# A change to a kernel

A Trainium2 kernel in raw Bass. Each change is traced through the code before it is run; then its result is given, and at the end why.

## The inputs

From the reference program:

~~~python
kernel_name = 'mk_conv_attn_hybrid_d2_conv_nchw128_r2_04ec46'
~~~

The reference program's inputs, by name, type and shape:

~~~text
x: float32 [8, 64, 32, 32]
L0_conv_offset_w: float32 [18, 64, 3, 3]
L0_conv_offset_b: float32 [18]
L0_conv_weight: float32 [64, 64, 3, 3]
L0_conv_bias: float32 [64]
L1_attn_w_q: float32 [1024, 64]
L1_attn_w_k: float32 [1024, 64]
L1_attn_w_v: float32 [1024, 64]
L1_attn_w_o: float32 [64, 1024]
L1_ffn_sigma: float32 [16]
L1_ffn_phi: float32 [2048, 16]
L1_ffn_M_u: float32 [4, 3, 64, 64]
L1_ffn_M_phi_plus: float32 [4, 16, 64, 64]
L1_ffn_M_phi_minus: float32 [4, 16, 64, 64]
L1_ffn_log_weights: float32 [4]
L1_ffn_gumbel: float32 [4]
~~~

## The kernel

This version passes the check below. Parts that the changes do not touch are left out, as marked.

~~~python
from contextlib import ExitStack
import numpy as np
import concourse.bass as bass
from concourse import mybir
F32 = mybir.dt.float32
BF16 = mybir.dt.bfloat16
F32R = mybir.dt.float32r
I32 = mybir.dt.int32
ALU = mybir.AluOpType
ACT = mybir.ActivationFunctionType
AX = mybir.AxisListType
P = 128
B, C, H, W = 8, 64, 32, 32
S = H * W
G = B // 2
NT = S // P
K2 = 9
HP = H + 2
PIX = HP * HP
NCH = -(-PIX // P)
FRONT = HP + 1
HEADS, E = 16, 64
NPAIR = HEADS // 2
# ... lines 24 to 36 left out
FIRST = 10
# ... lines 38 to 41 left out
class Chain:
    def __init__(self, eng, sem, base=0):
        self.eng, self.sem, self.base, self.n = eng, sem, base, 0
    def __call__(self, ins):
        self.n += 1
        ins.then_inc(self.sem, 1)
        self.eng.wait_ge(self.sem, self.base + self.n)
# ... lines 49 to 60 left out
def front_stage(nc, m, d):
    with ExitStack() as ctx:
# ... lines 63 to 78 left out
        at = sb("at", [P, NT, 2, K2, 2])
# ... lines 80 to 100 left out
        half = sb("half", [P, K2, 2, C])
# ... lines 102 to 109 left out
        xn = sb("xn", [P, 2, C])
        xT = sb("xT", [P, 2, P], F32R)
        xt = sb("xt", [P, 2, C])
# ... lines 113 to 120 left out
        psA = psXA[:, 2 * P:2 * P + 2 * G]
# ... lines 122 to 125 left out
        s_zero = sem("zero")
        s_dve = sem("dve")
# ... lines 128 to 133 left out
        s_conv = sem("conv")
# ... lines 135 to 139 left out
        s_table = sem("table")
# ... lines 141 to 154 left out
        s_xn = sem("xn")
# ... lines 156 to 175 left out
        with nc.Block() as block:
            @block.vector
            def _(dve):
                dve.memset(offw[:, :, :], 0.0).then_inc(s_zero, 1)
                dve.memset(offb[:, :], 0.0).then_inc(s_zero, 1)
                dve.memset(zrow[:, :], 0.0).then_inc(s_zero, 1)
                dve.memset(m.IDX[:, B * NT:TILES, :], 0).then_inc(s_zero, 1)
                dve.memset(m.Wc[:, B * NT:TILES, :, :], 0.0).then_inc(s_zero, 1)
                dve.memset(smpT[:, :, 4, :], 1.0).then_inc(s_zero, 1)
                dve.memset(xt[:, :, 0:1], 1.0).then_inc(s_zero, 1)
# ... lines 186 to 194 left out
            def _(pool):
                pool.memset(xpad[:, :, :, :], 0.0).then_inc(s_zero, 1)
                pool.memset(m.T[:, 0, :, :], 0.0).then_inc(s_zero, 1)
        with nc.Block() as block:
            @block.sync
            def _(sp):
                def table(g):
                    sp.wait_ge(s_pixT, 3 * g + 3)
                    for corner in range(4):
                        shift = HP * (corner // 2) + corner % 2
                        rows = d.table[FRONT - shift:FRONT - shift + B * PIX].rearrange(
                            "(g b r) k c -> g b r k c", b=2, r=PIX)
                        for b in range(2):
                            full = (NCH - 1) * P
                            sp.dma_start(
                                rows[g, b, 0:full, corner, :].rearrange("(n p) c -> p n c", p=P),
                                pixT[:, 0:NCH - 1, 64 * b:64 * b + 64]).then_inc(s_table, 16)
                            sp.dma_start(rows[g, b, full:PIX, corner, :],
                                         pixT[0:PIX - full, NCH - 1, 64 * b:64 * b + 64]).then_inc(s_table, 16)
# ... lines 214 to 216 left out
                for g in range(G):
# ... lines 218 to 227 left out
                for corner in range(4):
                    shift = HP * (corner // 2) + corner % 2
                    for n, first in ((FRONT - shift, 0), (shift, FRONT - shift + B * PIX)):
                        if n:
                            sp.dma_start(d.table[first:first + n, corner, :], zrow[0:n, :]).then_inc(s_ends, 16)
# ... lines 233 to 239 left out
                table(0)
                for image, t0, n in ((0, 0, NT), (1, NT, FIRST - NT)):
                    sp.dma_start(xs[:, t0:t0 + n, :].rearrange("c t n -> c (t n)"),
# ... lines 243 to 250 stand in the diff
                sp.wait_ge(s_mixing, WEIGHTS_MADE)
                sp.dma_start(d.mixu, m.mixu[:, :, :, :]).then_inc(s_mst, 16)
                for h in range(2):
                    sp.dma_start(d.phis[h].rearrange("(p n) -> p n", p=P), m.phis[:, h, :].bitcast(F32)).then_inc(s_mst, 16)
                for it in range(FIRST // 2):
                    image, t = divmod(2 * it, NT)
                    sp.wait_ge(s_xT, it + 1)
                    sp.dma_start(d.xn[image, :, t * P:(t + 2) * P],
# ... lines 259 to 264 stand in the diff
                sp.wait_ge(s_mst, 48)
                sp.wait_ge(s_st, 8 * FIRST + 16)
                sp.wait_ge(s_xtst, 8 * FIRST + 16)
                sp.wait_ge(s_xs, 32)
            @block.gpsimd
            def _(pool):
                do = Chain(pool, s_mixing)
# ... lines 272 to 286 left out
                for it in range(FIRST // 2):
                    for r in range(2):
# ... lines 289 to 291 left out
                        for k in range(K2):
                            pool.indirect_dma_start(
                                gat[:, r, k, :, :].rearrange("p q c -> p (q c)"), None,
                                d.table[0:2 * PIX].rearrange("r q c -> r (q c)"),
                                bass.IndirectOffsetOnAxis(idx[:, r, k:k + 1], 0)).then_inc(s_gath[r], 16)
            @block.vector
            def _(dve):
                do = Chain(dve, s_weights)
# ... lines 300 to 316 left out
                do = Chain(dve, s_dve)
                for g in range(G):
                    if g == 0:
                        dve.wait_ge(s_x, 16 * G)
# ... lines 321 to 323 left out
                for g in range(G):
# ... lines 325 to 329 left out
                do(dve.tensor_copy(mean[:, :], psA[:, 0:G]))
# ... lines 331 to 335 left out
                do(dve.tensor_scalar(gn_var[:, :], psA[:, G:2 * G], GN_EPS, None, ALU.add))
# ... lines 337 to 340 left out
                def pad(g):
                    if g >= 2:
                        dve.wait_ge(s_pixps, 3 * g - 3)
                    dve.tensor_scalar(xpad[:, g % 2, 1:H + 1, 1:W + 1], m.X[:, g, :].rearrange("p (h w) -> p h w", h=H),
                                      mean[:, g:g + 1], gn_rstd[:, g:g + 1], ALU.subtract, ALU.mult).then_inc(s_xpad, 1)
# ... lines 346 to 387 left out
                def tiles(it):
                    t_of = [(1 + (2 * it + r) // NT, (2 * it + r) % NT) for r in range(2)]
                    for r in range(2):
                        step = Chain(dve, s_step, it * N + 2 * r)
                        dve.wait_ge(s_gath[r], 16 * K2 * it + 16 * K2)
                        v = gat[:, r, :, :, :].rearrange("p k q c -> p (k q) c")
                        w = m.Wc[:, 2 * it + r, :, :].rearrange("p k q -> p (k q)").unsqueeze(2).to_broadcast([P, 4 * K2, C])
                        step(dve.tensor_tensor(v, v, w, ALU.mult))
                        step(dve.tensor_tensor(half[:, :, :, :].rearrange("p k q c -> p k (q c)"),
                                               gat[:, r, :, 0:2, :].rearrange("p k q c -> p k (q c)"),
                                               gat[:, r, :, 2:4, :].rearrange("p k q c -> p k (q c)"), ALU.add))
                        dve.sem_inc(s_gfree[r], 1)
                        dve.wait_ge(s_smpT, 2 * it + r + 1)
                        dve.tensor_tensor(smp[:, r, :].rearrange("p (k c) -> p k c", k=K2), half[:, :, 0, :],
                                          half[:, :, 1, :], ALU.add).then_inc(s_smp, 1)
                    step = Chain(dve, s_step, it * N + 4)
                    dve.wait_ge(s_out, 2 * it + 4)
                    for r in range(2):
                        ins = dve.bn_stats(stats[:, r, :], m.T[:, t_of[r][0], t_of[r][1], :])
                    step(ins)
                    dve.sem_inc(s_apart, 1)
                    for r in range(2):
                        ins = dve.bn_aggr(mv[:, r, :], stats[:, r, :])
                    step(ins)
                    step(dve.tensor_scalar(var[:, :], mv[:, :, 1], LN_EPS, None, ALU.add))
                    dve.sem_inc(s_var, 1)
                    dve.wait_ge(s_tstd, it + 1)
                    step(dve.reciprocal(rstd[:, :], std[:, :]))
                    for r in range(2):
                        ins = dve.tensor_scalar(xn[:, r, :], m.T[:, t_of[r][0], t_of[r][1], :], mv[:, r, 0:1], rstd[:, r:r + 1],
                                                ALU.subtract, ALU.mult)
                    ins.then_inc(s_xn, 1)
                    dve.wait_ge(s_xn, it + 1)
                    dve.wait_ge(s_xtst, 16 * it + 16)
                    dve.tensor_copy(xt[:, :, 1:C], xn[:, :, 1:C]).then_inc(s_xtl, 1)
                    dve.wait_ge(s_xh, it + 1)
                    dve.tensor_tensor(xT[C:P, :, :], psX[0:C, :, :], xT[0:C, :, :].bitcast(F32),
                                      ALU.subtract).then_inc(s_xT, 1)
# ... lines 426 to 440 stand in the diff
            def _(pe):
                def conv(g):
                    pe.wait_ge(s_xpad, g + 1)
                    pe.wait_ge(s_offS, g)
                    for tap in range(K2):
                        for part in range(2):
                            r, c = H // 2 * part + tap // 3, tap % 3
                            ins = pe.matmul(psO[C * part:C * part + C, :], offw[:, tap, :], xpad[:, g % 2, r:r + H // 2, c:c + W],
                                            start=(tap == 0), stop=(tap == K2 - 1))
                    ins.then_inc(s_conv, 1)
                def pixels(g):
                    flat = xpad[:, g % 2, :, :].rearrange("p h w -> p (h w)")
                    for n in range(NCH):
                        w = min(P, PIX - n * P)
                        group = 3 * g + n // 4
                        if n % 4 == 0 and group:
                            pe.wait_ge(s_pixT, group)
                        ins = pe.transpose(psP[0:w, (n % 4) * P:(n % 4) * P + P], flat[:, n * P:n * P + w],
                                           m.ident[:, :])
                        if n % 4 == 3:
                            ins.then_inc(s_pixps, 1)
                    ins.then_inc(s_pixps, 1)
                def offsets(g):
                    pe.wait_ge(s_offS, g + 1)
                    wait_apart(pe, s_offread, g, s_apart)
                    for q in range(4):
                        ins = pe.transpose(psT[:, P * q:P * q + P], offS[:, P * q:P * q + P], m.ident[:, :])
                    ins.then_inc(s_offT, 1)
                def tiles(it):
                    for r in range(2):
                        n = it * 2 + r
                        pe.wait_ge(s_smp, n + 1)
                        pe.wait_ge(s_evac, n + 2)
                        for k in range(5):
                            w = P if k < 4 else C
                            ins = pe.transpose(psD[0:w, k // 4, (k % 4) * P:(k % 4) * P + P], smp[:, r, k * P:k * P + w], m.ident[:, :])
                        ins.then_inc(s_smpT, 1)
                        pe.wait_ge(s_evac, n + 3)
                        pe.wait_ge(s_out, n + 1)
                        for k in range(5):
                            w = P if k < 4 else C + 1
                            pe.matmul(psR[:, r, 0:C], smpT[0:w, r, k, :], convw[0:w, k, :], start=(k == 0), stop=False)
                        pe.matmul(psR[:, r, 0:C], xs[:, n, :], m.ident[0:C, 0:C], start=False,
                                  stop=True).then_inc(s_res, 1)
                    pe.wait_ge(s_xn, it + 1)
                    if it:
                        pe.wait_ge(s_xT, it)
                    for r in range(2):
                        ins = pe.transpose(psX[0:C, r, :], xn[:, r, :], m.ident[:, :])
                    ins.then_inc(s_xnT, 1)
                pe.wait_ge(s_const, 64)
                pe.wait_ge(s_offw, 96)
                pe.wait_ge(s_mv, 1)
# ... lines 494 to 511 stand in the diff
                    act.wait_ge(s_conv, g + 1)
                    act.wait_ge(s_offT, g)
                    act.activation(offS[:, :], psO[:, :], ACT.Identity, bias=offb[:, :]).then_inc(s_offS, 1)
                def pixels(g):
                    for k, w, n in ((0, 4, P), (1, 4, P), (2, 1, P), (2, 1, PIX - (NCH - 1) * P)):
                        group = 3 * g + k
                        if n == P:
                            act.wait_ge(s_pixps, group + 1)
                        if k == 0 and g:
                            act.wait_ge(s_table, 256 * g)
                        first = 4 * k if n == P else NCH - 1
                        ins = act.activation(pixT[0:n, first:first + w, :].rearrange("p a b -> p (a b)"),
                                             psP[0:n, (first % 4) * P:(first % 4 + w) * P], ACT.Copy)
                        if k < 2 or n < P:
                            ins.then_inc(s_pixT, 1)
                def tiles(it):
                    for r in range(2):
                        n = it * 2 + r
                        act.wait_ge(s_smpT, n + 3)
                        act.wait_ge(s_res, n + 1)
                        act.activation(smpT[:, r, 0:4, :].rearrange("p k n -> p (k n)"), psD[:, 0, :], ACT.Copy)
                        act.activation(smpT[0:C, r, 4, :], psD[0:C, 1, 0:P], ACT.Copy).then_inc(s_evac, 1)
                    for r in range(2):
                        n = it * 2 + r
                        act.wait_ge(s_res, n + 3)
                        act.activation(m.T[:, 1 + n // NT, n % NT, :], psR[:, r, 0:C], ACT.Copy).then_inc(s_out, 1)
                    act.wait_ge(s_var, it + 1)
                    act.activation(std[:, :], var[:, :], ACT.Sqrt).then_inc(s_tstd, 1)
                    act.wait_ge(s_xnT, it + 1)
                    act.wait_ge(s_st, 16 * it + 16)
                    act.activation(xT[0:C, :, :], psX[0:C, :, :], ACT.Copy).then_inc(s_xh, 1)
# ... lines 543 to 545 left out
                act.activation(sig_half[:, :], sig_in[:, :], ACT.Sqrt).then_inc(s_sig, 1)
                act.wait_ge(s_sig, 17)
                act.activation(m.sig[:, :], sig_half[:, :], ACT.Sqrt)
# ... lines 549 to 559 stand in the diff
K_AT, Q_AT = (0, 3), (1, 2)
MAX_OF = {"a": [(0, 0, 1)], "b": [(1, 0, 2)], "c": [(2, 0, 3)], "d": [(3, 0, 4)],
          "e": [(4, 0, 4)], "f": [(5, 0, 4)], "g": [(6, 0, 4)], "h": [(7, 0, 4)],
          "i": [(5, 4, 2)], "j": [(4, 4, 1), (6, 4, 3)], "k": [(7, 4, 4)]}
UNITS = {
# ... lines 565 to 569 left out
        [("max", "f"), ("max", "h")]],
    1: [[("max", "i")],
# ... lines 572 to 579 stand in the diff
    return max(K_AT[k0 // 4], Q_AT[i // 4])
PAIR_MAX = [u for half in range(2) for units in UNITS[half] for u in units if u[0] == "max"]
FIRST_USE = {next(u for u in PAIR_MAX if uppers_of(u[1]) >= r): r
             for r in sorted({uppers_of(u[1]) for u in PAIR_MAX})}
def half_steps(half):
# ... lines 585 to 591 stand in the diff
              ("gather", 2), ("mask", 11)]
BODY_HEADS = 4
# ... lines 594 to 603 left out
ORDER = [(h, j, u) for h in range(BODY_HEADS) for j in range(NS) for u in [("S", j)] + UNITS[h % 2][j]]
AHEAD = [(2, NS - 1, ("rope", r)) for r in range(4)] + \
        [(3, NS - 1, u) for u in PAIR_MAX + [("row",)]]
N_BODY, N_AHEAD = len(ORDER), len(AHEAD)
# ... lines 608 to 611 left out
ACT_BASE = 2 * NS
ACT_AHEAD, DVE_AHEAD = ACT_BASE + reads_before(AHEAD, N_AHEAD, True), reads_before(AHEAD, N_AHEAD, False)
ACT_BODY, DVE_BODY = reads_before(ORDER, N_BODY, True), reads_before(ORDER, N_BODY, False)
def columns(step):
    tiles = STEPS[step]
    if len(tiles) == 1:
        width = S - P * tiles[0]
        lead = HB - width // 2 if width > HB else 0
        return lead, [(tiles[0], P * tiles[0], lead, lead + width)]
    if tiles[0] > tiles[1]:
        return P, [(tiles[0], S - 2 * P, 0, 2 * P), (tiles[1], P * tiles[1], 2 * P, 2 * P + S - P * tiles[1])]
    first = S - P * tiles[0]
    return 0, [(tiles[0], P * tiles[0], 0, first), (tiles[1], P * tiles[1], first, first + S - P * tiles[1])]
# ... lines 625 to 650 left out
def exp_read(head, step):
    at = ORDER.index((head % BODY_HEADS, step, ("S", step)))
    return reads_before(ORDER, at + 1, True) - (ACT_BODY if head < 0 else 0)
# ... lines 654 to 657 left out
def attention_stage(nc, m, d):
    NIT = B * HEADS // BODY_HEADS
    CB = HEADS // BODY_HEADS
    poff, pstep, ptot = {}, [], 0
    for tiles in STEPS:
        pstep.append(ptot)
        for j in tiles:
            poff[j] = ptot
            ptot += S - P * j
    with ExitStack() as ctx:
        sb, ps, sem = open_memory(nc, ctx, "attention")
        xb = sb("xb", [P, 2, S], F32R)
        wt = sb("wt", [P, 2, 2, 4, P], F32R)
        xt = sb("xt", [P, NT, C])
        wo = sb("wo", [P, HEADS, E + 1])
# ... lines 673 to 676 left out
        KB = sb("KB", [P, 4, S], F32R)
        QB = sb("QB", [P, 4, S], F32R)
# ... lines 679 to 700 left out
        xn = sb("xn", [P, C])
# ... lines 702 to 713 left out
        s_zero = sem("zero")
        s_ones = sem("ones")
        s_apart = sem("apart")
        s_in = [sem("in0"), sem("in1")]
        s_full = sem("full")
        s_act = sem("act")
        s_dve = sem("dve")
# ... lines 721 to 723 left out
        s_xt = [sem("xt0"), sem("xt1")]
# ... lines 725 to 736 left out
        s_low = sem("low")
        s_ql = sem("ql")
# ... lines 739 to 744 stand in the diff
                sp.dma_start(wv[:, :, :], d.wv).then_inc(s_wv, 16)
                sp.dma_start(wod[:, :, :], d.wo).then_inc(s_wv, 16)
# ... lines 747 to 752 stand in the diff
            def _(pe):
                pe.wait_ge(s_diff, 3)
# ... lines 755 to 758 left out
            def _(act):
                act.wait_ge(s_init, 3)
                act.wait_ge(s_wvo, 1)
                act.activation(wo[:, :, 0:E], pss[:, 0, :].rearrange("p (h e) -> p h e", h=HEADS), ACT.Copy).then_inc(s_wvo, 1)
            @block.gpsimd
            def _(pool):
                pool.memset(wo[:, :, :], 0.0).then_inc(s_init, 1)
                pool.wait_ge(s_init, 1)
# ... lines 767 to 772 stand in the diff
                dve.memset(wvd[:, :, :], 0.0).then_inc(s_diff, 1)
                dve.memset(yT[C:P, :, 0:HB], 0.0).then_inc(s_zero, 1)
                dve.wait_ge(s_wv, 32)
                dve.wait_ge(s_diff, 1)
# ... lines 777 to 788 stand in the diff
                dve.sem_inc(s_act, ACT_BASE)
                dve.memset(smpT[:, 4, :], 1.0).then_inc(s_zero, 1)
                dve.memset(xt_new[:, :, 0:1], 1.0).then_inc(s_zero, 1)
# ... lines 792 to 795 left out
                dve.sem_inc(s_H, 2)
                dve.sem_inc(s_T, 2)
# ... lines 798 to 807 stand in the diff
                    sp.wait_ge(s_H, done + r + 3)
                    for n in range(2):
                        rows, others = slice(E * n, E * n + E), slice(E * (1 - n), E * (1 - n) + E)
                        for dst in ((KA[rows, 2 * pp + n, cols], KB[rows, 2 * pp + n, cols]),
# ... lines 812 to 814 left out
                    for n in range(2):
                        rows, others = slice(E * n, E * n + E), slice(E * (1 - n), E * (1 - n) + E)
# ... lines 817 to 819 left out
                        else:
                            sp.dma_start(QB[rows, 2 * pp + n, cols].bitcast(F32),
                                         nat_l[rows, r, :].bitcast(F32)).then_inc(s_ql, 16)
                def row(pp, count):
                    wait_apart(sp, s_act, count, s_apart)
# ... lines 825 to 833 stand in the diff
                    wait_apart(sp, s_def, normed, s_apart)
# ... lines 835 to 844 stand in the diff
                row(0, ACT_AHEAD)
                roped = 0, places("rope")[3] + 1
                summed = 0, places("dR")[0] + 1
                spread = [reads_before(ORDER, i + 1, False) for i in places("dX")]
                row1, row0 = [reads_before(ORDER, i + 1, True) for i in places("row")]
                free1, free0 = [reads_before(ORDER, [o[0] for o in ORDER].index(h), True) for h in (0, 2)]
                with sp.Fori(0, B) as b:
                    with sp.Fori(0, CB) as c:
                        it = b * CB + c
                        for k, free, last_row in ((0, free1, row1), (1, free0, row0)):
                            pp = 1 - k
                            wait_apart(sp, s_act, it * ACT_BODY + (ACT_AHEAD + free), s_apart)
                            for r in range(4):
# ... lines 858 to 864 stand in the diff
                            row(pp, it * ACT_BODY + (ACT_AHEAD + last_row))
                            store(k, b + ((c + 1) // CB + 1), ((c + 1) % CB) * 2 + k,
                                  DEF_STEPS * 2 * it + (DEF_STEPS * (k + 1) + (NORMED + 1)), it * DVE_BODY + (DVE_AHEAD + spread[k]))
# ... lines 868 to 874 stand in the diff
                sp.wait_ge(s_in[1], 32 * NIT + 32)
                sp.wait_ge(s_dup, KQ_COPIES * (2 * NIT + 1))
                sp.wait_ge(s_ql, 64 * (2 * NIT + 1))
                sp.wait_ge(s_row, 32 * (2 * NIT + 1))
                for half in range(2):
                    sp.wait_ge(s_xt[half], 16 * B + 16)
            @block.tensor
            def _(pe):
                def unit(h, u, slot, it, head=None):
# ... lines 884 to 887 left out
                    if kind == "S":
# ... lines 889 to 893 left out
                        for kt_, q0, c0, c1 in columns(j)[1]:
                            for a, (kt, qt) in enumerate(((KA, QA), (KB, QB))):
# ... lines 896 to 898 left out
                    elif kind == "max":
# ... lines 900 to 902 left out
                        for i, k0, nk in MAX_OF[u[1]]:
                            q, kt = (i % 4) * P, (k0 % 4) * P
                            width = max(nk * P, 2 * P)
                            for n in range(2):
                                rows = slice(E * n, E * n + E)
# ... lines 908 to 911 left out
                            if k0 + nk == i + 1:
                                for a in range(2):
                                    for n in range(2):
                                        rows = slice(E * n, E * n + E)
# ... lines 916 to 918 left out
                    elif kind == "row":
                        pe.wait_ge(s_mx, 2 * it + (k + 2))
                        ins = pe.transpose(out[0:2 * NT, 0:P], mx[:, :, :].rearrange("p n t -> p (n t)"), m.ident[:, :])
                    elif kind == "rope":
                        w, c = ROPE_OF[u[1]]
                        if u[1] == 0:
                            pe.wait_ge(s_in[pp], 32 * (it + k + 1))
                        for a in range(2):
                            for part in range(2):
                                ins = pe.matmul(out[:, a * HB:(a + 1) * HB], wt[:, pp, part, 2 * (1 - w) + a, :],
                                                xb[:, pp, c * HB:(c + 1) * HB], start=(part == 0), stop=(part == 1))
                    elif kind == "dT":
# ... lines 931 to 934 left out
                    elif kind == "dR":
                        pe.wait_ge(s_act, it * ACT_BODY + (ACT_AHEAD + reads_before(ORDER, places("dT")[k] + 1, True)))
# ... lines 937 to 941 left out
                    elif kind == "dX":
                        wait_apart(pe, s_def, DEF_STEPS * 2 * it + (DEF_STEPS * (k + 1) + NORMED), s_apart)
                        ins = pe.transpose(out[0:C, 0:P], xn[:, :], m.ident[:, :])
                    elif kind == "out":
# ... lines 946 to 948 left out
                def project(out, buffer, count, head):
                    pe.wait_ge(s_y, count)
                    for t in range(NT):
                        ins = pe.matmul(out[:, t * P:t * P + E + 1], yT[:, buffer, t * P:(t + 1) * P], wo[:, head, :],
                                        start=True, stop=True)
                    ins.then_inc(s_full, 1)
                def pv(it, h, j, b=None):
# ... lines 956 to 958 left out
                    for half in range(2):
                        if h == 0 and j == HALF_STEPS[half][0]:
                            pe.wait_ge(s_xt[half], 16 * b + 16)
                    for n, (half, kt_, c0, c1) in enumerate(halves(j)):
                        q = poff[kt_] - P * kt_
                        first = (j, n) == OPENING[half, c0 // HB]
                        ins = pe.matmul(psY[C * half:C * half + C, c0:c1], xt[:, kt_, :], probs[:, q + c0:q + c1],
# ... lines 966 to 972 left out
                for n, (h, _, u) in enumerate(AHEAD):
                    if n >= SLOTS:
                        by_act = AHEAD[n - SLOTS][2][0] in BY_ACT
                        pe.wait_ge(s_act if by_act else s_dve,
                                   (ACT_BASE if by_act else 0) + reads_before(AHEAD, n - SLOTS, by_act) + 1)
                    unit(h, u, n % SLOTS, -1)
                    if n == 3:
                        pe.wait_ge(s_xt[0], 16)
                        pe.wait_ge(s_xt[1], 16)
                        for j in range(NS - PV_LAG):
                            pv(0, -1, j)
                with pe.Fori(0, B) as b:
                    with pe.Fori(0, CB) as c:
                        it = b * CB + c
                        for n, (h, j, u) in enumerate(ORDER):
                            pv_due(it, n, "before" if u[0] == "S" else None, b)
                            if n >= SLOTS:
                                by_act = ORDER[n - SLOTS][2][0] in BY_ACT
# ... lines 991 to 999 stand in the diff
                for j in range(NS - PV_LAG, NS):
                    pv(NIT, -1, j)
                pe.wait_ge(s_act, NIT * ACT_BODY + ACT_AHEAD)
                pe.wait_ge(s_dve, NIT * DVE_BODY + DVE_AHEAD)
                project(pss[:, 0, :], 1, BODY_HEADS * NIT + 1, HEADS - 1)
            @block.scalar
            def _(act):
# ... lines 1007 to 1010 left out
                def unit(h, u, slot, n, it):
                    if u[0] == "S":
# ... lines 1013 to 1017 left out
                        act.activation(probs[:, pstep[j]:pstep[j] + width], pss[:, slot, lead:lead + width], ACT.Exp,
                                       scale=float(E) ** -0.5).then_inc(s_act, 1)
                    if u[0] == "dT":
                        act.wait_ge(s_full, n + 1)
                        act.activation(smpT[:, 0:4, :].rearrange("p k n -> p (k n)"), pss[:, slot, 0:4 * P], ACT.Copy)
                        act.activation(smpT[0:C, 4, :], pss[0:C, slot, 4 * P:5 * P], ACT.Copy).then_inc(s_act, 1)
                    if u[0] == "dR":
                        act.wait_ge(s_full, n + 1)
                        act.activation(m.tiles[:, 2 * it + (h // 2 + FIRST + NT), :], pss[:, slot, 0:C],
                                       ACT.Copy).then_inc(s_act, 1)
                    if u[0] == "row":
                        act.wait_ge(s_full, n + 1)
                        act.activation(rows_b[:, :], pss[0:2 * NT, slot, 0:P], ACT.Copy, scale=-1.0).then_inc(s_act, 1)
                def upper(r, pair):
                    if not isinstance(pair, int) or pair:
                        wait_apart(act, s_dup, KQ_COPIES * pair, s_apart)
                    act.wait_ge(s_sum, 4 * pair + r + 3)
# ... lines 1035 to 1050 left out
            def _(dve):
                def scale_out(slot, buffer, before):
                    out = pss[:, slot, :].rearrange("p (t c) -> p t c", t=NT)
                    dve.reciprocal(rec[:, :], out[:, :, E]).then_inc(s_rec, 1)
                    wait_apart(dve, s_T, before + 1, s_apart)
                    dve.wait_ge(s_rec, before + 1)
                    dve.tensor_tensor(scaled[:, buffer, :, :], out[:, :, 0:E],
                                      rec[:, :].unsqueeze(2).to_broadcast([P, NT, E]), ALU.mult).then_inc(s_dve, 1)
                def unit(h, u, slot, n, R, seen, before=None):
                    if u[0] not in BY_ACT:
                        dve.wait_ge(s_full, n + 1)
                    if u[0] == "max":
# ... lines 1063 to 1067 left out
                        ins.then_inc(s_dve, 1)
                        if u == PAIR_MAX[-1]:
                            dve.wait_ge(s_dve, seen)
                            dve.tensor_tensor(mx[:, :, NT // 2:NT], mx[:, :, NT // 2:NT], mx_far[:, :, :],
                                              ALU.max).then_inc(s_mx, 1)
                    if u[0] == "rope":
                        r = u[1]
                        c = ROPE_OF[r][1]
                        cols = slice(c * HB, (c + 1) * HB)
                        dve.wait_ge(s_sum, R + r + 1)
                        dve.tensor_tensor(tA[:, r % 2, :], pss[:, slot, 0:HB], cosT[:, cols], ALU.mult)
                        dve.tensor_tensor(tB[:, r % 2, :], pss[:, slot, HB:2 * HB], sinT[:, cols],
                                          ALU.mult).then_inc(s_dve, 1)
                    if u[0] == "out":
                        scale_out(slot, h % 2, before)
                def deform(op, it, k):
                    step = Chain(dve, s_def, DEF_STEPS * 2 * it + (DEF_STEPS * (k + 1)))
                    if op[0] == "m":
# ... lines 1086 to 1088 left out
                        w = m.Wc[:, 2 * it + (k + FIRST), 3 * x:3 * x + 3, :].rearrange("p k q -> p (k q)")
                        dve.tensor_tensor(v, v, w.unsqueeze(2).to_broadcast([P, 12, C]), ALU.mult).then_inc(s_def, 1)
                    elif op == "a0":
# ... lines 1092 to 1094 left out
                    elif op == "a1":
# ... lines 1096 to 1099 left out
                    else:
                        tile = m.tiles[:, 2 * it + (k + FIRST + NT), :]
                        step.n = 5
                        summed = reads_before(ORDER, places("dR")[k] + 1, True)
                        wait_apart(dve, s_act, it * ACT_BODY + (ACT_AHEAD + summed), s_apart)
# ... lines 1105 to 1115 left out
                        step(dve.tensor_scalar(xn[:, :], tile, mv[:, 0:1], rstd[:, 0:1], ALU.subtract, ALU.mult))
                        dve.wait_ge(s_store, 64 * it + (32 * k + 32))
                        dve.tensor_copy(xt_new[:, k, 1:C], xn[:, 1:C]).then_inc(s_def, 1)
                def spread(slot, n, it, k):
# ... lines 1120 to 1122 left out
                    dve.tensor_tensor(xT[C:P, k, :], pss[0:C, slot, 0:P], xT[0:C, k, :].bitcast(F32),
                                      ALU.subtract).then_inc(s_dve, 1)
                for n, (h, _, u) in enumerate(AHEAD):
                    unit(h, u, n % SLOTS, n, 0, reads_before(AHEAD, n + 1, False))
                with dve.Fori(0, B) as b:
                    with dve.Fori(0, CB) as c:
                        it = b * CB + c
                        for n, (h, j, u) in enumerate(ORDER):
                            if u[0] == "dX":
                                spread((N_AHEAD + n) % SLOTS, it * N_BODY + (N_AHEAD + n), it, h // 2)
                            else:
                                unit(h, u, (N_AHEAD + n) % SLOTS, it * N_BODY + (N_AHEAD + n), 8 * it + (4 * (h // 2) + 4),
                                     it * DVE_BODY + (DVE_AHEAD + reads_before(ORDER, n + 1, False)), BODY_HEADS * it + h)
# ... lines 1136 to 1141 left out
            def _(pool):
                def add(r, read, pair):
                    if not isinstance(pair, int) or 4 * pair + r > 1:
                        wait_apart(pool, s_low, 4 * pair + (r - 1), s_apart)
                    pool.wait_ge(s_dve, read)
                    pool.tensor_tensor(qk[:, r % 2, :], tA[:, r % 2, :], tB[:, r % 2, :], ALU.add).then_inc(s_sum, 1)
                def lower(r, pair):
                    if not isinstance(pair, int) or pair:
                        wait_apart(pool, s_ql if ROPE_OF[r][0] else s_dup, (64 if ROPE_OF[r][0] else KQ_COPIES) * pair, s_apart)
                    wait_apart(pool, s_sum, 4 * pair + r + 3, s_apart)
                    pool.wait_ge(s_H, 4 * pair + r + 3)
                    pool.tensor_tensor(nat_l[:, r, :], qk[:, r % 2, :], nat_h[:, r, :].bitcast(F32),
                                       ALU.subtract).then_inc(s_low, 1)
                def add_out(read, buffer, image, before):
                    wait_apart(pool, s_T, before + 2, s_apart)
                    wait_apart(pool, s_dve, read, s_apart)
# ... lines 1158 to 1160 left out
                def causal(j, written):
                    wait_apart(pool, s_act, written, s_apart)
# ... lines 1163 to 1186 left out
                with pool.Fori(0, B) as b:
                    with pool.Fori(0, CB) as c:
                        it = b * CB + c
                        for k in range(2):
                            pair = 2 * it + (k + 1)
# ... lines 1192 to 1209 left out
def spectral_stage(nc, m, d):
    with ExitStack() as ctx:
# ... lines 1212 to 1229 left out
        s_zero = sem("zero")
# ... lines 1231 to 1298 left out
        def phases(k, u, rows, b):
            src, half = u // 2, u % 2
            flat = eo[rows, k % 2, :, :, b, 2 * P * half:2 * P * half + 2 * P].rearrange("q o p n -> q (o p) n")
            return flat[:, 0:4:3, :] if src == 0 else flat[:, 1:3, :]
        with nc.Block() as block:
            @block.sync
            def _(sp):
                sp.dma_start(perm[:, :, :, :], d.perm).then_inc(s_perm, 16)
                sp.wait_ge(s_zero, 1)
# ... lines 1308 to 1311 left out
            def _(pool):
                pool.memset(mixu[:, :, :, :, :], 0.0).then_inc(s_zero, 1)
# ... lines 1314 to 1321 left out
        with nc.Block() as block:
            @block.sync
            def _(sp):
# ... lines 1325 to 1336 left out
                sp.wait_ge(s_out, 16 * G + 16)
# ... lines 1338 to 1366 left out
            def _(pe):
                pe.wait_ge(s_perm, 17)
                pe.wait_ge(s_mixu, 32)
                with pe.Fori(0, G) as g:
                    def conv(k):
                        pe.wait_ge(s_tz[k % 2], 64 * KF // 2 * g + 64 * (k // 2) + 64)
                        for u in range(4):
                            src, half = u // 2, u % 2
                            pe.wait_ge(s_lo, 64 * g + 4 * k + u + 1)
                            wide = LAGS + 1 - src
                            for n, (x, y) in enumerate(((0, 0), (0, 1), (1, 0))):
                                both = tz[:, k % 2, y, 0:2 * wide].rearrange("p (o n) -> p o n", o=2)
                                for a in range(2 * half + 2):
                                    first = max(P * a, 2 * P * half)
                                    width = 2 * P * (half + 1) - first
                                    lag = P + first - P * a
                                    ins = pe.matmul(psE[:, u, :].rearrange("q (o n) -> q o n", o=2)[:, :, 2 * P - width:2 * P],
                                                    up[:, x, src, a, :], both[:, :, lag:lag + width],
                                                    start=(n == 0 and a == 0), stop=(n == 2 and a == 2 * half + 1))
                            ins.then_inc(s_full, 1)
# ... lines 1387 to 1492 left out
def program(nc, a, out):
# ... lines 1494 to 1502 left out
    d.table = nc.dram_tensor("table", (FRONT + B * PIX, 4, C), F32).ap()
    d.xn = nc.dram_tensor("xn", (B + 2, P, S), F32).ap()
    d.xt = nc.dram_tensor("xt", (B + 2, P, NT, C), F32).ap()
    d.wsplit = nc.dram_tensor("wsplit", (NPAIR, P, 2, 4 * P), F32).ap()
# ... lines 1507 to 1514 left out
        m.tiles = sb("T", [P, (B + 1) * NT + FIRST, C])
# ... lines 1516 to 1529 left out
def constants():
# ... lines 1531 to 1537 left out
    image = 2 * np.arange(G)[:, None, None, None] + np.arange(2)[None, None, :, None]
# ... lines 1539 to 1552 left out
    for half in range(2):
        rows = np.arange(E * half, E * half + E)
        masks[:, 1 + half] = np.tile(np.eye(P, dtype=f)[rows], (2, 1))
        masks[:, 3 + half] = np.tile(later[rows], (2, 1))
# ... lines 1557 to 1592 left out
~~~

## The check

Each version is built for the chip and then run in the instruction-level simulator with its race detector on. The run must end, and the outputs must be finite and agree with the reference within bounds. A version can fail by a data race, a semaphore race, a deadlock, NaN or inf, wrong values, a read of memory that it has not written, or a refusal by the build. The simulator fills memory that was never written with NaN and refuses most reads of bytes that still belong to an earlier tile.

## Change 1, to the kernel above

~~~diff
--- before.py
+++ after.py
@@ -243,8 +243,7 @@
                                  d.x[image].rearrange("c h w -> c (h w)")[:, 0:n * P]).then_inc(s_xs, 16)
                 for h in range(2):
                     sp.dma_start(wf[C * h:C * h + C], d.w4.rearrange("g p n -> p g n")).then_inc(s_pw, 16)
-                for g in range(1, G):
-                    table(g)
+                table(1)
                 sp.wait_ge(s_wh, 2)
                 for h in range(2):
                     sp.dma_start(d.wsplit[:, :, h, :].rearrange("g p n -> p g n"), ws[:, h, :, :].bitcast(F32)).then_inc(s_wst, 16)
@@ -259,6 +258,8 @@
                                  xT[:, :, :].rearrange("p r n -> p (r n)").bitcast(F32)).then_inc(s_st, 16)
                     sp.wait_ge(s_xtl, it + 1)
                     sp.dma_start(d.xt[image, :, t:t + 2, :], xt[:, :, :]).then_inc(s_xtst, 16)
+                    if it < 2:
+                        table(it + 2)
                 sp.wait_ge(s_table, 256 * G)
                 sp.wait_ge(s_const, 64)
                 sp.wait_ge(s_wst, 32)
@@ -426,15 +427,15 @@
                 pad(0)
                 pad(1)
                 draw(0)
-                pad(2)
                 draw(1)
-                pad(3)
                 split()
                 tiles(0)
+                pad(2)
+                tiles(1)
                 draw(2)
-                tiles(1)
+                pad(3)
+                tiles(2)
                 draw(3)
-                tiles(2)
                 for it in range(3, FIRST // 2):
                     tiles(it)
             @block.tensor
@@ -494,18 +495,18 @@
                 pe.matmul(psA[:, 0:G], pair_avg[:, :], dev[:, :], start=True, stop=True).then_inc(s_avg, 1)
                 pe.wait_ge(s_sq, 1)
                 pe.matmul(psA[:, G:2 * G], pair_avg[:, :], gn_var[:, :], start=True, stop=True).then_inc(s_avg, 1)
-                for g in range(3):
+                for g in range(2):
                     conv(g)
                     pixels(g)
                     offsets(g)
-                conv(3)
-                pixels(3)
                 pe.wait_ge(s_w, 48)
                 pe.wait_ge(s_xs, 32)
-                tiles(0)
-                offsets(3)
-                for it in range(1, FIRST // 2):
+                for it in range(FIRST // 2):
                     tiles(it)
+                    if it < 2:
+                        conv(it + 2)
+                        pixels(it + 2)
+                        offsets(it + 2)
             @block.scalar
             def _(act):
                 def offsets(g):
@@ -549,11 +550,14 @@
                 act.wait_ge(s_sq, 2)
                 act.activation(dev[:, :], gn_var[:, :], ACT.Sqrt).then_inc(s_std, 1)
                 act.wait_ge(s_offw, 96)
-                for g in range(G):
+                for g in range(2):
                     offsets(g)
                     pixels(g)
                 for it in range(FIRST // 2):
                     tiles(it)
+                    if it < 2:
+                        offsets(it + 2)
+                        pixels(it + 2)
 STEPS = [(0,), (7, 6), (4, 5), (2,), (3,), (1,)]
 NS = len(STEPS)
 ROPE_OF = ((0, 0), (1, 0), (1, 1), (0, 1))
@@ -572,8 +576,8 @@
         [("max", "e"), ("max", "k"), ("dT",)],
         [("max", "j"), ("max", "g"), ("dR",)],
         [("out",), ("row",)],
-        [],
-        [("dX",)]],
+        [("dX",)],
+        []],
 }
 def uppers_of(name):
     i, k0, _ = MAX_OF[name][-1]
@@ -585,7 +589,7 @@
     steps = [j for j, tiles in enumerate(STEPS) if any(t // 4 == half for t in tiles)]
     return steps[0], steps[-1]
 HALF_STEPS = [half_steps(half) for half in range(2)]
-DEFORM_AT = {(0, 0): ["m0", "m1"], (0, 1): ["m2"], (0, 3): ["a0"], (1, 0): ["a1"], (1, 3): ["s"]}
+DEFORM_AT = {(0, 0): ["m0", "m1"], (0, 1): ["m2"], (0, 3): ["a0"], (1, 0): ["a1"], (1, 2): ["s"]}
 POOL_ORDER = [("mask", 0), ("add", 0), ("add", 1), ("mask", 1), ("lower", 0), ("add", 2), ("mask", 2), ("lower", 1),
               ("mask", 3), ("add", 3), ("lower", 2), ("mask", 4), ("lower", 3), ("mask", 5), ("token", 0),
               ("mask", 6), ("gather", 0), ("mask", 7), ("gather", 1), ("mask", 8), ("mask", 9), ("token", 1), ("mask", 10),
@@ -739,6 +743,13 @@
         s_rec = sem("rec")
         s_T = sem("T")
         s_y = sem("y")
+        def load(sp, r, image, pair):
+            sp.dma_start(xb[:, r, :].bitcast(F32), d.xn[image]).then_inc(s_in[r], 16)
+            sp.dma_start(wt[:, r, :, :, :].rearrange("p s a n -> p (s a n)").bitcast(F32),
+                         d.wsplit[pair].rearrange("p s n -> p (s n)")).then_inc(s_in[r], 16)
+        def tokens(sp, half, image):
+            tiles = slice(4 * half, 4 * half + 4)
+            sp.dma_start(xt[:, tiles, :], d.xt[image, :, tiles, :]).then_inc(s_xt[half], 16)
         with nc.Block() as block:
             @block.sync
             def _(sp):
@@ -747,6 +758,10 @@
                 sp.dma_start(cosT[:, :], d.cos).then_inc(s_const, 16)
                 sp.dma_start(sinT[:, :], d.sin).then_inc(s_const, 16)
                 sp.dma_start(mask_f[:, :, :], d.masks).then_inc(s_const, 16)
+                load(sp, 0, 0, 0)
+                for half in range(2):
+                    tokens(sp, half, 0)
+                load(sp, 1, 0, 1)
                 sp.wait_ge(s_wv, 32)
                 sp.wait_ge(s_const, 48)
             @block.tensor
@@ -767,6 +782,11 @@
                 for half in range(2):
                     pool.memset(wo[C * half:C * half + 1, :, E:E + 1], 1.0).then_inc(s_init, 1)
                     pool.wait_ge(s_init, 2 + half)
+                do = Chain(pool, s_ones)
+                do(pool.memset(KB[E:P, 0:4:2, :].bitcast(F32), 0.0))
+                do(pool.memset(KB[0:E, 1:4:2, :].bitcast(F32), 0.0))
+                do(pool.memset(KB[E:E + 2, 0:4:2, :].bitcast(F32), 1.0))
+                do(pool.memset(KB[0:2, 1:4:2, :].bitcast(F32), 1.0))
                 pool.memset(probs[:, :], 1.0).then_inc(s_ones, 1)
             @block.vector
             def _(dve):
@@ -777,12 +797,8 @@
                 for n in range(2):
                     dve.tensor_tensor(wvd[:, :, C * n + 1:C * n + C], wv[:, :, 1:C],
                                       wv[:, :, 0:1].to_broadcast([C, HEADS, C - 1]), ALU.subtract).then_inc(s_diff, 1)
-                for t in (QB, KB):
-                    dve.memset(t[E:P, 0:4:2, :].bitcast(F32), 0.0)
-                    dve.memset(t[0:E, 1:4:2, :].bitcast(F32), 0.0).then_inc(s_zero, 1)
-                dve.wait_ge(s_zero, 3)
-                dve.memset(KB[E:E + 2, 0:4:2, :].bitcast(F32), 1.0)
-                dve.memset(KB[0:2, 1:4:2, :].bitcast(F32), 1.0).then_inc(s_zero, 1)
+                dve.memset(QB[E:P, 0:4:2, :].bitcast(F32), 0.0)
+                dve.memset(QB[0:E, 1:4:2, :].bitcast(F32), 0.0).then_inc(s_zero, 1)
                 dve.tensor_copy(identb[:, :], m.ident[:, :]).then_inc(s_zero, 1)
                 dve.wait_ge(s_const, 48)
                 dve.tensor_copy(mask_b[:, :, :], mask_f[:, :, :]).then_inc(s_zero, 1)
@@ -798,10 +814,6 @@
         with nc.Block() as block:
             @block.sync
             def _(sp):
-                def load(r, image, pair):
-                    sp.dma_start(xb[:, r, :].bitcast(F32), d.xn[image]).then_inc(s_in[r], 16)
-                    sp.dma_start(wt[:, r, :, :, :].rearrange("p s a n -> p (s a n)").bitcast(F32),
-                                 d.wsplit[pair].rearrange("p s n -> p (s n)")).then_inc(s_in[r], 16)
                 def copy(pp, r, done):
                     w, c = ROPE_OF[r]
                     cols = slice(c * HB, (c + 1) * HB)
@@ -825,9 +837,6 @@
                     for n in range(2):
                         at = E * (1 - n)
                         sp.dma_start(QB[at:at + 1, 2 * pp + n, :].bitcast(F32), rows_b[NT * n:NT * n + NT, :].bitcast(F32)).then_inc(s_row, 16)
-                def tokens(half, image):
-                    tiles = slice(4 * half, 4 * half + 4)
-                    sp.dma_start(xt[:, tiles, :], d.xt[image, :, tiles, :]).then_inc(s_xt[half], 16)
                 def residual(r, image, t):
                     sp.dma_start(xs[:, r, :], d.x.rearrange("b c h w -> b c (h w)")[image, :, bass.ds(t * P, P)]).then_inc(s_xs, 16)
                 def store(k, image, t, normed, spread):
@@ -835,10 +844,6 @@
                     sp.dma_start(d.xt[image, :, t, :], xt_new[:, k, :]).then_inc(s_store, 16)
                     wait_apart(sp, s_dve, spread, s_apart)
                     sp.dma_start(d.xn[image, :, bass.ds(t * P, P)], xT[:, k, :].bitcast(F32)).then_inc(s_store, 16)
-                load(0, 0, 0)
-                for half in range(2):
-                    tokens(half, 0)
-                load(1, 0, 1)
                 residual(0, FIRST // NT, FIRST % NT)
                 for r in range(4):
                     copy(0, r, 0)
@@ -858,7 +863,7 @@
                                 copy(pp, r, 8 * it + 4 * (1 + k))
                             wait_apart(sp, s_full, it * N_BODY + (N_AHEAD + roped[k]), s_apart)
                             wait_apart(sp, s_store, 64 * it + (32 * k + 64), s_apart)
-                            load(k, (b + (c + 1) // CB) % B, ((c + 1) % CB) * 2 + k)
+                            load(sp, k, (b + (c + 1) // CB) % B, ((c + 1) % CB) * 2 + k)
                             wait_apart(sp, s_full, it * N_BODY + (N_AHEAD + summed[k]), s_apart)
                             ahead = c + (1 + k)
                             residual(pp, (b + (ahead // CB + 1)) % B, (ahead % CB) * 2 + pp)
@@ -868,7 +873,7 @@
                     for half in range(2):
                         wait_apart(sp, s_store, 256 * b + 256, s_apart)
                         sp.wait_ge(s_pv, BODY_HEADS * NS * CB * b + (BODY_HEADS * NS * CB + HALF_STEPS[half][1] + 1))
-                        tokens(half, (b + 1) % B)
+                        tokens(sp, half, (b + 1) % B)
                 sp.wait_ge(s_in[0], 32 * NIT + 32)
                 sp.wait_ge(s_xs, 32 * NIT + 16)
                 sp.wait_ge(s_store, 64 * NIT + 64)
@@ -991,9 +996,11 @@
                                 count = reads_before(ORDER, n - SLOTS, by_act) + 1
                                 pe.wait_ge(s_act if by_act else s_dve,
                                            it * (ACT_BODY if by_act else DVE_BODY) + ((ACT_AHEAD if by_act else DVE_AHEAD) + count))
-                            elif n < 2:
-                                pe.wait_ge(s_act, it * ACT_BODY + (ACT_AHEAD - 1 + n))
-                                pe.wait_ge(s_dve, it * DVE_BODY + (DVE_AHEAD - 1 + n))
+                            else:
+                                if n != 1:
+                                    pe.wait_ge(s_act, it * ACT_BODY + (ACT_AHEAD - (n == 0)))
+                                if n != 2:
+                                    pe.wait_ge(s_dve, it * DVE_BODY + (DVE_AHEAD - (n == 0)))
                             unit(h, u, (N_AHEAD + n) % SLOTS, it, (BODY_HEADS * c + HEADS - 1) % HEADS if h == 0 else BODY_HEADS * c + (h - 1))
                             pv_due(it, n, "after" if u[0] == "S" else None, b)
                             pv_due(it, n, "end" if n + 1 == N_BODY or ORDER[n + 1][2][0] == "S" else None, b)
~~~

### Trace

1. Hunks in order.
- Front sync: `table(1)` stays early; `table(2)` and `table(3)` move into the `it` loop. Touches d.table, pixT, s_pixT, s_table.
- Front vector: `pad(2)`, `pad(3)`, `draw(2)`, `draw(3)` are interleaved with `tiles`. Touches xpad, s_xpad, s_pixps.
- Front tensor and scalar: groups 2 and 3 of conv, pixels and offsets follow `tiles(0)` and `tiles(1)`. Touches psO, psP, psT, offS, pixT.
- UNITS[1]: `("dX",)` moves from step 5 to step 4. DEFORM_AT: "s" moves from (1,3) to (1,2).
- Attention: `load` and `tokens` move to block 1 (xb, wt, xt, s_in, s_xt).
- KB memsets move to the pool under s_ones; QB stays on the vector engine; a wait on s_zero goes.
- Tensor loop: slot waits for n = 0, 1, 2 change.

2. Front, xpad ring. `pad(2)` overwrites xpad[:,0] after `dve.wait_ge(s_pixps, 3 * g - 3)` = 3. NCH = ceil(1156/128) = 10, so `pixels(0)` increments at n = 3, 7 and 9: three. These transposes follow `conv(0)` on the tensor queue, where matmuls complete in program order, as the Trainium skill's TensorE page states. `pad(3)` waits for 6. The ring is protected.

3. Is there a cycle around group 2? PE finishes `tiles(0)`, then `conv(2)` needs s_xpad 3 (pad(2), after the vector engine's `tiles(0)`) and s_offS 2. ACT, after `tiles(0)`, runs `offsets(2)`: s_conv 3, s_offT 2. ACT `pixels(2)` needs s_table 512, that is `table(1)`, which sync issues before its loop once s_pixT is 6. PE `pixels(2)` needs s_pixT 6, 7, 8, released by ACT one by one. PE `offsets(2)` needs s_offS 3 and s_offread 2, the latter presumably from draw(1), whose body is left out. The vector engine's `tiles(0)` ends on s_xh 1 from ACT `tiles(0)`, which needs only s_xnT from PE `tiles(0)`. No edge points forward.

4. Group 3. Sync at it = 0 stores xn and xt, then `table(2)` waits for s_pixT 9, which ACT `pixels(2)` gives before ACT `tiles(1)`. The stores of it = 0 precede `table(2)`, so `s_xtst` 32 and `s_st` 32 for `tiles(1)` are available. ACT `pixels(3)` needs s_table 768 = tables 0 to 2, and table(2) does not need `tiles(1)`. `table(3)` needs s_pixT 12, after ACT `tiles(1)`; the vector engine's `tiles(2)` wants s_xtst 48 from it = 1, issued before `table(3)`. `draw(2)` needs offT 3, posted by PE before its `tiles(1)`. PE `offsets(3)` needs s_offread 3, from draw(2), which precedes `pad(3)`. The order is acyclic.

5. Could s_table 256*g be met by mixed increments? One table makes 4·2·2 DMAs of 16 = 256. table(g) starts only after s_pixT 3g+3, and ACT reaches that after waiting for s_table 256g. The count is never shared between two tables in flight. The gather reads `d.table[0:2 * PIX]`; table(1) starts at row FRONT − shift + 2·PIX, at least 2·PIX, hence disjoint. The pool's own wait on s_table is left out; the slice agrees with group 0 alone.

6. PSUM in the front. The declarations are left out. Old code ran `tiles(0)` right behind `conv(3)`/`pixels(3)` with no wait on ACT's reads of psO or psP before the psD transposes, so aliasing of those with psD would already collide. The new interleaving pairs the same buffers; conv is still held by s_offS, pixels by s_pixT, offsets by s_offread.

7. Does sync still finish everything? `s_table` 1024, `s_st` 96, `s_xtst` 96, `s_wst` 32 are waited for before the block ends. Thus d.xn[0], d.xt[0] and d.wsplit are in DRAM before attention's early `load`. Its four tiles-per-half and image 0 come from it = 0 to 3, all stored.

8. Early loads. xb, wt and xt have no printed writer in block 1. Each load gives s_in[r] 32, and the consumer waits `pe.wait_ge(s_in[pp], 32 * (it + k + 1))`; xt is held by `pe.wait_ge(s_xt[0], 16)`. All names are defined before use, and every call now passes `sp`. Whether wv, mask_f or wvd are views of xb lies in lines left out.

9. KB on the pool. Writes: zero KB[64:128] even heads, zero KB[0:64] odd heads, ones KB[64:66] and KB[0:2]. Pool instructions are no barrier among its cores, but `Chain` waits after each, at s_ones 1, 2, 3, 4. Operands are SBUF float32, legal for the pool. The removed `dve.wait_ge(s_zero, 3)` ordered zeros before ones in KB; the chain replaces it. QB has no second writer in the block. s_zero now ends two lower; the printed lines hold no attention wait on it besides the removed one, and lines 792 to 795 are not shown. A wait on s_ones is not printed either.

10. Slots. The old branch `n < 2` leaves n = 2 alone. The new body ends row, S4, dX, S5, and AHEAD ends max, max, row. n = 0 reuses S4 or a max: act total−1 or dve total−1; the code gives both. n = 1 reuses dX or the last max: dve total; the code gives it since n != 2. n = 2 reuses S5 or row: act total; given since n != 1. For n = 0 at it > 0, S4 is the next-to-last ACT read, so total−1 suffices. All three hold.

11. dX and "s". Does the moved "s" block something dR needs? "s" waits for s_act through dR, which sits in step 2 of the same head. ACT before dR needs S2, dT and earlier rope work; UNITS[1] has no rope, and `out` of step 3 comes later on ACT, PE and pool alike (("token", 1) stands after ("mask", 9)). No back edge appears.
PE's dX at step 4 waits for s_def NORMED, given by "s" before its s_store wait. The s_def order m0, m1, m2, a0, a1, s is kept, so its counts stand. xn is rewritten by the next "s" only after `spread` has waited for dX's s_full.

12. Derived counts: `spread`, `places("dX")`, `exp_read` and `reads_before` all come from ORDER, so moving dX shifts them together. N_BODY is unchanged, keeping the slot rotation. The store of xT still waits for s_dve `spread[k]`.

13. No fault follows from the printed lines. The riskiest access is PE's reuse of slots at the loop edge, closed by `if n != 2: pe.wait_ge(s_dve, ...)` and its act twin; the unseen risk is aliasing of xb or xt in attention's first block, or a hidden s_zero count. The forecast is a pass.

Verdict before the run: it passes the check (chance of passing: 79 in 100).

### Result

The version passed the check.

## Why change 1 passed

A near version failed with a data race:

~~~text
RaceCondition: Serialization hazard (Pool instruction with Q7 core 0 writing SBUF partitions 64-79 then Pool instruction with Q7 core 4 writing SBUF partitions 64-79): the earlier instruction is Pool instruction #122 and engine Pool is only synchronized with Pool instructions through #121 when the current instruction issues; two Q7 cores both reading, or both writing, the same 16 SBUF partitions at the same time can corrupt data and hang the Pool engine (seen on trn2 hardware). Make the Pool engine wait for the earlier instruction's completion before it issues the current one.
Earlier instruction:
[cut]
~~~

From that version to this one:

~~~diff
--- before.py
+++ after.py
@@ -783,9 +783,9 @@
                     pool.memset(wo[C * half:C * half + 1, :, E:E + 1], 1.0).then_inc(s_init, 1)
                     pool.wait_ge(s_init, 2 + half)
-                pool.memset(KB[E:P, 0:4:2, :].bitcast(F32), 0.0)
-                pool.memset(KB[0:E, 1:4:2, :].bitcast(F32), 0.0).then_inc(s_ones, 1)
-                pool.wait_ge(s_ones, 1)
-                pool.memset(KB[E:E + 2, 0:4:2, :].bitcast(F32), 1.0)
-                pool.memset(KB[0:2, 1:4:2, :].bitcast(F32), 1.0).then_inc(s_ones, 1)
+                do = Chain(pool, s_ones)
+                do(pool.memset(KB[E:P, 0:4:2, :].bitcast(F32), 0.0))
+                do(pool.memset(KB[0:E, 1:4:2, :].bitcast(F32), 0.0))
+                do(pool.memset(KB[E:E + 2, 0:4:2, :].bitcast(F32), 1.0))
+                do(pool.memset(KB[0:2, 1:4:2, :].bitcast(F32), 1.0))
                 pool.memset(probs[:, :], 1.0).then_inc(s_ones, 1)
             @block.vector
~~~

The easiest place to break was the chain of Pool memsets on KB before `pool.memset(probs[:, :], 1.0)`. In a Pool instruction the Q7 cores are counted from the operand's start partition. So `KB[E:P]` and `KB[E:E + 2]`, starting at 64, use core 0 for partitions 64-79, while a memset from partition 0 over more than 64 partitions uses core 4 there.

In the near version the last two KB memsets had no wait before `probs`. The message reports core 0 and then core 4 both writing 64-79, with Pool synchronized only through #121 and the earlier instruction #122. The pair is likely `KB[E:E + 2]` followed by `probs`: `KB[0:E]` covers only 64 partitions and gives core 4 nothing, and the earlier zero memsets lay before `pool.wait_ge(s_ones, 1)`.

Here `do = Chain(pool, s_ones)` makes Pool wait for s_ones 1, 2, 3, 4 after the four memsets, so every KB write has completed before `probs` issues. The rule comes from the message; the Trainium skill's GPSIMD page agrees that consecutive Pool instructions are no barrier between cores. The simulator pass proves nothing about a chip; not run there.

The trace in hindsight. Step 9 decided it: it says `Chain` waits after each KB memset, at s_ones 1 to 4. It did not name `probs` as the next writer or count cores from the start partition, and step 13 put the main risk in the slots.

Step 3 is false in "which needs only s_xnT from PE": before `s_xh`, ACT `tiles(0)` also waits for s_smpT 3 and 4, s_res 1 to 4, s_var 1 and s_st 16. No cycle follows from them. Step 1 is wrong that the slot waits for n = 0 change: they keep their values, and only those for n = 1 and n = 2 change. Step 11 is wrong to place `out` on ACT: the printed ACT `unit` has no `out` branch, and `scale_out` runs on the vector engine.

Steps 2, 4 and 10 recount correctly. Steps 5, 6, 8, 9 and 11 rest partly on left-out lines: the Pool's wait on s_table, the PSUM declarations, aliasing, s_zero waits and the `spread` wait. For the simulated run the pass settles these doubts.

To carry over. When memsets move to Pool and start at different partitions, count the Q7 cores from each operand's start partition, and check for a completion wait before the next Pool instruction that reaches the same 16 partitions through another core, including the unchanged one that follows.
